# A change to a kernel

A Trainium2 kernel in raw Bass. Each change is traced through the code before it is run; then its result is given, and at the end why.

## The inputs

From the reference program:

~~~python
kernel_name = 'mk_adaln_d2_jaxref_r8_2cc54f'
~~~

The reference program's inputs, by name, type and shape:

~~~text
L0_attn_x: float32 [16, 256, 128]
L0_attn_Wq: float32 [128, 128]
L0_attn_Wv: float32 [128, 128]
L0_attn_Wc: float32 [128, 128]
L0_attn_Wp1: float32 [128, 128]
L0_attn_Wp2: float32 [128, 128]
L0_attn_identity: float32 [128]
L0_ffn_Wqkv: float32 [6, 128, 3072]
L0_ffn_q_scale: float32 [6, 64]
L0_ffn_k_scale: float32 [6, 64]
L0_ffn_Wo: float32 [6, 1024, 128]
L0_ffn_ln_g: float32 [6, 128]
L0_ffn_ln_b: float32 [6, 128]
L0_ffn_W1: float32 [6, 128, 682]
L0_ffn_b1: float32 [6, 682]
L0_ffn_W2: float32 [6, 341, 128]
L0_ffn_b2: float32 [6, 128]
L0_c: float32 [16, 128]
L0_wmod: float32 [128, 768]
L1_attn_wqkv: float32 [128, 144]
L1_attn_bqkv: float32 [144]
L1_attn_w_attn_out: float32 [128, 128]
L1_attn_b_attn_out: float32 [128]
L1_attn_w_in: float32 [128, 512]
L1_attn_conv_w: float32 [256, 4]
L1_attn_conv_b: float32 [256]
L1_attn_w_xproj: float32 [256, 40]
L1_attn_w_dt: float32 [8, 256]
L1_attn_b_dt: float32 [256]
L1_attn_A_log: float32 [256, 16]
L1_attn_Dp: float32 [256]
L1_attn_w_out: float32 [256, 128]
L1_ffn_router_w: float32 [128, 16]
L1_ffn_wg_r: float32 [16, 128, 32]
L1_ffn_wu_r: float32 [16, 128, 32]
L1_ffn_wd_r: float32 [16, 32, 128]
L1_ffn_wg_s: float32 [2, 128, 64]
L1_ffn_wu_s: float32 [2, 128, 64]
L1_ffn_wd_s: float32 [2, 64, 128]
L1_c: float32 [16, 128]
L1_wmod: float32 [128, 768]
~~~

## The kernel

This version passes the check below. Parts that the changes do not touch are left out, as marked.

~~~python
from contextlib import ExitStack
import numpy as np
import concourse.bass as bass
from concourse import mybir
ALU = mybir.AluOpType
ACT = mybir.ActivationFunctionType
AX = mybir.AxisListType
F32 = mybir.dt.float32
BF16 = mybir.dt.bfloat16
P = 128
B = 16
T = 256
TT = T // P
# ... lines 14 to 18 left out
    def sb(self, ctx, name, shape, dt=F32):
        return ctx.enter_context(self.nc.sbuf_tensor(name, shape, dt))
    def ps(self, ctx, name, shape, dt=F32):
        return ctx.enter_context(self.nc.psum_tensor(name, shape, dt))
def sems(nc, ctx, names):
    return [ctx.enter_context(nc.semaphore(n)) for n in names.split()]
# ... lines 25 to 28 left out
    for this, after in zip(ids, ids[1:] + [None]):
# ... lines 30 to 33 left out
def setup_stage(k):
    nc, d = k.nc, k.dram
    with ExitStack() as ctx:
# ... lines 37 to 43 left out
        loaded, exped, siluing, silu_ready, mod_ready, gating, gate_ready = sems(
# ... lines 45 to 54 left out
        def _(act):
            act.wait_ge(loaded, 80)
            nc.scalar.activation(sig[:, :, :], cT[:, :, :], ACT.Exp, scale=-1.0).then_inc(exped, 1)
        @block.vector
        def _(dve):
            dve.wait_ge(exped, 1)
# ... lines 61 to 104 left out
def polar_stage(k):
    nc, d = k.nc, k.dram
    steps = polar_schedule()
    with ExitStack() as ctx:
# ... lines 109 to 114 left out
        G = k.ps(ctx, "polar_G", [P, 512])
# ... lines 116 to 128 left out
        def _(act):
            act.wait_ge(summed, 1)
            nc.scalar.activation(norm[:, :], NN[:, :], ACT.Sqrt).then_inc(normed, 1)
            for n in range(len(steps)):
                act.wait_ge(next_x, n + 1)
                nc.scalar.activation(X[:, :, :], v(XN), ACT.Copy).then_inc(stored, 1)
# ... lines 135 to 178 left out
def rows_stage(k, which, pairs):
    nc = k.nc
    with ExitStack() as ctx:
        row_ps = k.ps(ctx, f"rows{which}_ps", [P, 2, 4, P])
        filled, copied = sems(nc, ctx, f"ro{which}_filled ro{which}_copied")
# ... lines 184 to 186 left out
        def _(pe):
            for f, (source, target, c) in enumerate(fills):
                if f >= 2:
                    pe.wait_ge(copied, f - 1)
# ... lines 191 to 195 left out
        def _(dve):
            for f, (source, target, c) in enumerate(fills):
                dve.wait_ge(filled, f + 1)
                nc.vector.tensor_copy(target[:, c:c + 4, :], row_ps[:, f % 2, :, :]).then_inc(copied, 1)
def modulate_stage(k, which, xhat, scale_row, shift_row):
    nc = k.nc
    G = 4
# ... lines 203 to 213 left out
def residual_stage(k, which, y, gate_row):
    nc = k.nc
    G = 4
# ... lines 217 to 232 left out
def norm_stage(k, which, xhat):
    nc = k.nc
    NG, G = 4, NT // 4
    with ExitStack() as ctx:
# ... lines 237 to 239 left out
        centred, squared, summed, meaned, rooted = sems(
# ... lines 241 to 254 left out
        def _(dve):
            for g in range(NG):
# ... lines 257 to 261 left out
                nc.vector.tensor_tensor(xhat[:, s, :], k.x[:, s, :], mean[:, s].unsqueeze(2).to_broadcast([P, G, P]),
                                        ALU.subtract).then_inc(centred, 1)
                scale_group(dve, g)
        @block.scalar
        def _(act):
            for g in range(NG):
                act.wait_ge(centred, g + 1)
# ... lines 269 to 284 left out
def scan_stage(k, xhat, gate_row):
# ... lines 286 to 297 left out
    at = nup
# ... lines 299 to 307 left out
    with ExitStack() as ctx:
# ... lines 309 to 398 left out
        def _(act):
            nc.scalar.preload_act_table_set('natural_log_exp_and_others')
            for b in range(B):
# ... lines 402 to 407 left out
                nc.scalar.activation(vT[:, b, :], z_ps[:, b % 2, 0:T], ACT.Copy).then_inc(v_stored, 1)
# ... lines 409 to 434 left out
        def _(dve):
# ... lines 436 to 438 left out
            nc.vector.tensor_copy(E[:, 0, :], idn[:, 0:1].to_broadcast([P, B])).then_inc(inited, 1)
# ... lines 440 to 476 left out
DEPTH, HEADS, HD, WIN = 6, 16, 64, 32
INNER = HEADS * HD
FF = int(P * 4 * 2 / 3)
PAIRS = HEADS // 2
NW = T // WIN
WPT = P // WIN
# ... lines 483 to 485 left out
TILES = UNITS * TT
# ... lines 487 to 491 left out
        self.sem, self.n = ctx.enter_context(nc.semaphore(name)), n
    def at(self, u, j):
        return (u + 2) * self.n + j
    def start(self, engine):
        engine.sem_inc(self.sem, 2 * self.n)
class Step:
    def __init__(self, I, k):
        self.I, self.k = I, k
    def tile(self, lag):
# ... lines 501 to 506 stand in the diff
        return not isinstance(self.I, int) or 0 <= self.tile(lag) < TILES
    def has_input(self):
        return self.k % 2 == 1 and (not isinstance(self.I, int) or self.tile(0) < TILES)
    def pair(self):
        return self.I * 2 + (self.k // 4 - 2)
    def has_pair(self):
        return not isinstance(self.I, int) or 0 <= self.pair() < UNITS // 2
    def before(self):
        return Step(self.I, self.k - 1) if self.k else Step(self.I - 1, STEPS8 - 1)
    def fills(self):
        names = []
        if self.k % 4 == 1 and self.has_pair():
            names.append("x")
# ... lines 520 to 530 stand in the diff
    for k in range(STEPS8):
        for name in Step(0, k).fills():
            first[k, name] = count
            count += 1
    start, here, loop = count, 0, {}
    for k in range(STEPS8):
# ... lines 537 to 539 left out
    count, last = start + here * (ROUNDS - 1), {}
# ... lines 541 to 546 left out
def place(step, name):
    if isinstance(step.I, int) and step.I == 0:
        return FIRST_FILLS[step.k, name]
    if isinstance(step.I, int) and step.I == ROUNDS:
        return LAST_FILLS[step.k, name]
    return (step.I - 1) * ROUND_FILLS + (LOOP_START + LOOP_FILLS[step.k, name])
def all_steps(engine, body):
    for k in range(STEPS8):
        body(Step(0, k))
    with engine.Fori(1, ROUNDS) as I:
        for k in range(STEPS8):
            body(Step(I, k))
    for k in range(STEPS8):
        body(Step(ROUNDS, k))
def transformer_stage(k, z):
    nc, d = k.nc, k.dram
    with ExitStack() as ctx:
        sb = lambda name, shape, dt=F32: k.sb(ctx, "tf_" + name, shape, dt)
        Wqkv = sb("Wqkv", [P, 3 * INNER])
        Wo = sb("Wo", [P, PAIRS, P])
        W1 = sb("W1", [P, 2 * FF])
        W2 = sb("W2", [P, 3, P])
        b1 = sb("b1", [P, 6])
        ln_gb = sb("ln_gb", [P, 2])
        eps = sb("eps", [P, 1])
        base = sb("base", [P, 4, TT, HD])
        table = sb("table", [P, 4, TT, HD])
# ... lines 574 to 579 stand in the diff
        qk = sb("qk", [P, TT, 2, INNER])
        rot = sb("rot", [P, 2, INNER])
        sq = sb("sq", [P, 2, INNER])
        ss = sb("ss", [P, TT, 2 * HEADS])
# ... lines 584 to 590 stand in the diff
        hold = sb("hold", [P, TT, PAIRS, 2, HD])
        mx = sb("mx", [P, TT, 2, PAIRS])
        den = sb("den", [P, TT, PAIRS, 2])
        rden = sb("rden", [P, TT, PAIRS, 2])
        z1 = sb("z1", [P, 2, 4, P])
        z2 = sb("z2", [P, 4, P])
# ... lines 597 to 606 left out
        mult = probT[:, :, :, :].rearrange("p t a c -> p (t a c)")[:, 0:DEPTH * 4 * HD]\
            .rearrange("p (l s e) -> p l s e", l=DEPTH, s=4)
        psum = k.ps(ctx, "tf_psum", [P, 8, 512])
        proj, trans, score, mixed = psum[:, 0:2], psum[:, 2:4], psum[:, 4:6], psum[:, 6:8]
        flat2 = lambda x: x.rearrange("p a c -> p (a c)")
        ev = lambda name, n=1: Event(nc, ctx, "tf_" + name, n)
        consts, mults, zeroed, masks_ready, tabled, tables_saved, weights = sems(
            nc, ctx, "tf_consts tf_mults tf_zeroed tf_masks_ready tf_tabled tf_tables_saved tf_weights")
        filled, copied = sems(nc, ctx, "tf_filled tf_copied")
        zu_ready, zr_ready, zsh_ready, z_saved = ev("zu_ready", 48), [ev("zr_ready0", 16), ev("zr_ready1", 16)], \
            ev("zsh_ready", 48), ev("z_saved", 16)
        q_ok, k_ok, v_ok, out_ok, ff_ok = ev("q_ok"), ev("k_ok"), ev("v_ok"), ev("out_ok"), ev("ff_ok")
# ... lines 619 to 625 stand in the diff
            ev(n) for n in "ln_stats ln_moments ln_logged ln_rstd xn_ready".split())
        hidden, gelued, gated, y_done, y_added = ev("hidden", 3), ev("gelued", 3), ev("gated", 3), ev("y_done"), ev("y_added")
        block = ctx.enter_context(nc.Block())
        @block.sync
        def _(sp):
            for e in (zu_ready, zr_ready[0], zr_ready[1], zsh_ready, z_saved, q_ok, k_ok, v_ok, out_ok, ff_ok):
                e.start(sp)
            sp.dma_start(base[:, :, :, :], d["rope"]).then_inc(consts, 16)
            sp.dma_start(mask32[:, :, :], d["local_mask"]).then_inc(consts, 16)
            for l in range(DEPTH):
                sp.dma_start(mult[:, l, :, :], d["rope_scales"][l:l + 1, :, :].to_broadcast([P, 4, HD])).then_inc(mults, 16)
            def load_columns(l, kind):
                sp.dma_start(Wqkv[:, kind * INNER:(kind + 1) * INNER],
                             d["Wqkv_split"][l, :, kind * INNER:(kind + 1) * INNER]).then_inc(weights, 16)
# ... lines 640 to 656 left out
            def shift_output(U, unit):
                g, s = unit // 2, unit % 2 * 2
                sp.wait_ge(z_added.sem, z_added.at(U * 2 + 1, 1))
# ... lines 660 to 689 left out
            def unit(G, i, later, pair, change=None, layer=None, first=False):
                nonlocal loads
                U, J = G * 4 + i, G * 2 + (i // 2 - 2)
                if later is not None:
                    sp.wait_ge(filled, place(Step(G, 2 * i + 1), "input") + 1)
                    load_input(later)
                if change == "qk":
                    sp.wait_ge(roped.sem, roped.at(U * 2 + 1, 1))
                    load_columns(layer, 0)
                    load_table(layer, 0)
                    loads += 2
                    sp.wait_ge(weights, 16 * loads)
                sp.sem_inc(q_ok.sem, 1)
                if change == "qk":
                    sp.wait_ge(roped.sem, roped.at(U * 2 + 1, 2))
                    load_columns(layer, 1)
                    load_table(layer, 1)
                    loads += 2
# ... lines 708 to 714 stand in the diff
                if not (first and i == 0):
                    sp.sem_inc(v_ok.sem, 1)
                if pair is not None:
                    save_pair(pair, J)
                    if change == "ff":
                        load_ff_weights(layer)
                        loads += 4
                        sp.wait_ge(weights, 16 * loads)
                    sp.sem_inc(ff_ok.sem, 1)
# ... lines 724 to 732 left out
            for l in range(DEPTH):
                G = l * 4
                for i in range(4):
                    change = {0: "v", 1: "out", 3: "ff"}.get(i) if l else None
                    pair = (i + B - 5) // 2 if i % 2 and l else None
# ... lines 738 to 757 left out
        def _(pool):
            for e in (added, normed, prob_ready):
                e.start(pool)
            nc.gpsimd.memset(xsT[:, :, 0:WIN], 0.0).then_inc(zeroed, 1)
# ... lines 762 to 764 left out
            nc.gpsimd.memset(kT[:, :, 0:WIN], 0.0).then_inc(zeroed, 1)
# ... lines 766 to 771 left out
            def normalise(step, kind):
# ... lines 773 to 776 left out
                nc.gpsimd.tensor_tensor(v, v, rn[:, t, HEADS * kind:HEADS * (kind + 1)].unsqueeze(2)
                                        .to_broadcast([P, HEADS, HD]), ALU.mult).then_inc(normed.sem, 1)
            def weigh(step):
                tau, t = step.tile(2), step.t(2)
                pool.wait_ge(den_inv.sem, den_inv.at(tau, 1))
                v = prob[:, t, :, :, :]
                nc.gpsimd.tensor_tensor(v, v, rden[:, t, :, :].unsqueeze(3).to_broadcast([P, PAIRS, 2, HD]), ALU.mult)\
                    .then_inc(prob_ready.sem, 1)
            def body(step):
# ... lines 786 to 791 left out
                if step.has(2):
# ... lines 793 to 795 left out
        def _(pe):
            for e in (projected, v_done, scored, pv_done, out_done, hidden, y_done):
                e.start(pe)
            def turn(count, source):
                for j in range(count):
                    last = nc.tensor.transpose(flat2(trans)[:, j * P:(j + 1) * P], source(j), k.ident[:, :])
                return last
            def turn_input(F, U):
                pe.wait_ge(zu_ready.sem, zu_ready.at(U, 48))
                pe.wait_ge(copied, F + 1)
                turn(TT, lambda t: zu[:, t, :]).then_inc(filled, 1)
            def project(step, kind):
                tau, t = step.tile(0), step.t(0)
# ... lines 809 to 835 stand in the diff
                pe.wait_ge(normed.sem, normed.at(step.tile(1), kind + 1))
                pe.wait_ge(copied, place(step, "k" if kind else "q") + 1)
                turn(PAIRS, lambda j: qk[:, t, kind, j * P:(j + 1) * P]).then_inc(filled, 1)
# ... lines 839 to 845 stand in the diff
                for pair in range(PAIRS):
                    for w in range(WPT):
# ... lines 848 to 856 stand in the diff
                t = step.t(3)
                pe.wait_ge(prob_ready.sem, prob_ready.at(step.tile(3), 1))
                pe.wait_ge(copied, place(step, "p") + 1)
                turn(PAIRS, lambda j: prob[:, t, j, :, :].rearrange("p b e -> p (b e)")).then_inc(filled, 1)
# ... lines 861 to 877 stand in the diff
                if not last.has_pair():
                    return
                if last.k % 4 == 1:
                    pe.wait_ge(gated.sem, gated.at(last.pair(), 1))
                elif last.k % 4 == 2:
                    pe.wait_ge(gated.sem, gated.at(last.pair(), 3))
                elif last.k % 4 == 3:
                    pe.wait_ge(y_added.sem, y_added.at(last.pair(), 1))
            def output(step):
                tau, t = step.tile(4), step.t(4)
                pe.wait_ge(o_copied.sem, o_copied.at(tau, 1))
                if t == 0:
                    pe.wait_ge(out_ok.sem, out_ok.at(step.I * 4 + (step.k // 2 - 2), 1))
                mixed_free(step)
                for pair in range(PAIRS):
                    last = nc.tensor.matmul(mixed[:, 0, 0:P], oT[:, t, pair, :], Wo[:, pair, :],
                                            start=(pair == 0), stop=(pair == PAIRS - 1))
                last.then_inc(out_done.sem, 1)
            def turn_xn(step):
                pe.wait_ge(xn_ready.sem, xn_ready.at(step.pair(), 1))
                pe.wait_ge(copied, place(step, "x") + 1)
                turn(4, lambda j: xn[:, j, :]).then_inc(filled, 1)
            def widen(step, j):
                J = step.pair()
                c, m = FF_BLOCKS[j]
                if j == 0:
                    pe.wait_ge(copied, place(step, "x") + 2)
# ... lines 905 to 907 left out
                if step.has(3):
                    pe.wait_ge(o_copied.sem, o_copied.at(step.tile(3), 1))
                elif step.has(4):
                    pe.wait_ge(z_added.sem, z_added.at(step.tile(4), 1))
                for bank, side in ((0, FF), (1, 0)):
                    last = nc.tensor.matmul(mixed[0:m, bank, :], W1[:, side + c:side + c + m], xnT[:, :],
                                            start=True, stop=True)
                last.then_inc(hidden.sem, 1)
            def narrow(step):
                J = step.pair()
                pe.wait_ge(gated.sem, gated.at(J, 3))
                if step.has(3):
                    pe.wait_ge(o_copied.sem, o_copied.at(step.tile(3), 1))
                elif step.has(4):
                    pe.wait_ge(z_added.sem, z_added.at(step.tile(4), 1))
                for s in range(4):
                    for j, (c, m) in enumerate(FF_BLOCKS):
                        m = m + (j == 2)
                        last = nc.tensor.matmul(mixed[:, 0, s * P:(s + 1) * P], hT[0:m, j, s * P:(s + 1) * P],
                                                W2[0:m, j, :], start=(j == 0), stop=(j == 2))
                last.then_inc(y_done.sem, 1)
            def body(step):
# ... lines 930 to 939 stand in the diff
                    output(step)
                if step.has(0):
                    project(step, 1)
                if step.has(1):
# ... lines 944 to 953 stand in the diff
                    widen(step, 0)
                elif ff == 2:
# ... lines 956 to 967 stand in the diff
        @block.scalar
        def _(act):
            for e in (squared, logged, rn_ready, v_kept, exped, o_copied, ln_logged, ln_rstd, gelued):
                e.start(act)
            act.sem_inc(copied, 1)
            act.wait_ge(zeroed, 5)
            def copy_input(F, slot):
                act.wait_ge(filled, F + 1)
                nc.scalar.activation(xsT[:, slot, WIN:WIN + T], trans[:, 0, 0:T], ACT.Copy).then_inc(copied, 1)
            def square(step, kind):
                act.wait_ge(roped.sem, roped.at(step.tile(0), kind + 1))
                act.wait_ge(summed.sem, summed.at(step.tile(1), kind + 1))
                nc.scalar.activation(sq[:, kind, :], flat2(proj), ACT.Square).then_inc(squared.sem, 1)
            def inverse_norm(step):
                tau, t = step.tile(0), step.t(0)
                act.wait_ge(clamped.sem, clamped.at(tau, 1))
# ... lines 984 to 993 stand in the diff
                src = flat2(trans).rearrange("p (a c) -> p a c", a=PAIRS)
                dst = kT[:, :, WIN + t * P:WIN + (t + 1) * P] if kind else qT[:, t, :, :]
                nc.scalar.activation(dst, src, ACT.Copy).then_inc(copied, 1)
            def exponential(step):
                t = step.t(2)
                act.wait_ge(centred.sem, centred.at(step.tile(2), 1))
                x = prob[:, t, :, :, :].rearrange("p a b e -> p (a b e)")
                nc.scalar.activation(x, x, ACT.Exp, scale=QK_SCALE).then_inc(exped.sem, 1)
            def copy_probs(step):
                act.wait_ge(filled, place(step, "p") + 1)
                nc.scalar.activation(probT[:, step.t(3), :, :], flat2(trans).rearrange("p (a c) -> p a c", a=PAIRS),
                                     ACT.Copy).then_inc(copied, 1)
            def keep_out(step):
                act.wait_ge(pv_done.sem, pv_done.at(step.tile(3), 1))
                nc.scalar.activation(oT[:, step.t(3), :, :], flat2(mixed).rearrange("p (a c) -> p a c", a=PAIRS),
                                     ACT.Copy).then_inc(o_copied.sem, 1)
            def inverse_deviation(J):
                act.wait_ge(ln_moments.sem, ln_moments.at(J, 1))
                nc.scalar.activation(rstd[:, :], moments[:, :, 1], ACT.Ln, bias=eps[:, 0:1]).then_inc(ln_logged.sem, 1)
                act.wait_ge(ln_logged.sem, ln_logged.at(J, 1))
                nc.scalar.activation(rstd[:, :], rstd[:, :], ACT.Exp, scale=-0.5).then_inc(ln_rstd.sem, 1)
            def copy_xn(step):
                act.wait_ge(filled, place(step, "x") + 1)
                act.wait_ge(ff_ok.sem, ff_ok.at(step.pair(), 1))
                nc.scalar.activation(xnT[:, :], trans[:, 0, :], ACT.Identity, scale=ln_gb[:, 0:1], bias=ln_gb[:, 1:2])\
                    .then_inc(copied, 1)
            def gelu(J, j):
                m = FF_BLOCKS[j][1]
                act.wait_ge(hidden.sem, hidden.at(J, j + 1))
                nc.scalar.activation(gel[0:m, j % 2, :], mixed[0:m, 0, :], ACT.Gelu, bias=b1[0:m, 3 + j:4 + j])\
                    .then_inc(gelued.sem, 1)
            def body(step):
                ff = step.k % 4 if step.has_pair() else None
                if ff is not None and ff in (2, 3):
# ... lines 1028 to 1051 stand in the diff
                    inverse_norm(step)
                if ff == 1:
# ... lines 1054 to 1061 stand in the diff
            copy_input(0, 0)
            all_steps(act, body)
        @block.vector
        def _(dve):
            for e in (roped, summed, clamped, maxed, centred, den_sum, den_inv, z_added, ln_stats, ln_moments,
                      xn_ready, gated, y_added):
                e.start(dve)
            dve.wait_ge(consts, 32)
# ... lines 1070 to 1075 stand in the diff
                nc.vector.tensor_tensor(target[:, l % 4 * 512:(l % 4 + 1) * 512].rearrange("p (s t e) -> p s t e", s=4, t=TT),
                                        base[:, :, :, :], mult[:, l, :, :].unsqueeze(2).to_broadcast([P, 4, TT, HD]),
                                        ALU.mult).then_inc(tabled, 1)
            def rope(step, kind):
                tau, t = step.tile(0), step.t(0)
                dve.wait_ge(projected.sem, projected.at(tau, kind + 1))
                if step.before().has(1):
                    dve.wait_ge(filled, place(step.before(), "k" if kind else "q") + 1)
                v = flat2(proj).rearrange("p (h e) -> p h e", e=HD)
                cos = table[:, 2 * kind, t:t + 1, :].to_broadcast([P, HEADS, HD])
                nc.vector.tensor_tensor(qk[:, t, kind, :].rearrange("p (h e) -> p h e", e=HD), v, cos, ALU.mult)
                dve.wait_ge(added.sem, added.at(tau - 1, kind + 1))
                swapped = flat2(proj).rearrange("p (h a e) -> p h a e", a=2, e=HD // 2)[:, :, ::-1, :]
                sin = table[:, 2 * kind + 1, t:t + 1, :].to_broadcast([P, HEADS, HD]).rearrange("p h (a e) -> p h a e", a=2)
# ... lines 1090 to 1097 left out
            def clamp(step):
                tau, t = step.tile(0), step.t(0)
                dve.wait_ge(summed.sem, summed.at(tau, 2))
                nc.vector.tensor_scalar(ss[:, t, :], ss[:, t, :], 1e-24, None, ALU.max).then_inc(clamped.sem, 1)
            def centre(step):
                tau, t = step.tile(2), step.t(2)
                dve.wait_ge(scored.sem, scored.at(tau, 1))
                s = score.rearrange("p b (a e) -> p b a e", e=HD)
                nc.vector.tensor_reduce(mx[:, t, :, :], s, AX.X, ALU.max).then_inc(maxed.sem, 1)
                dve.wait_ge(maxed.sem, maxed.at(tau, 1))
                nc.vector.tensor_tensor(prob[:, t, :, :, :].rearrange("p a b e -> p b a e"), s,
                                        mx[:, t, :, :].unsqueeze(3).to_broadcast([P, 2, PAIRS, HD]), ALU.subtract)\
                    .then_inc(centred.sem, 1)
            def denominator(step):
                tau, t = step.tile(2), step.t(2)
                dve.wait_ge(exped.sem, exped.at(tau, 1))
                nc.vector.tensor_reduce(den[:, t, :, :], prob[:, t, :, :, :], AX.X, ALU.add).then_inc(den_sum.sem, 1)
                dve.wait_ge(den_sum.sem, den_sum.at(tau, 1))
                nc.vector.reciprocal(rden[:, t, :, :], den[:, t, :, :]).then_inc(den_inv.sem, 1)
            def add_output(step):
                tau, t, unit = step.tile(4), step.t(4), step.unit(4)
                g, s = unit // 2, unit % 2 * 2 + t
                dve.wait_ge(out_done.sem, out_done.at(tau, 1))
                if t == 0:
                    e = zr_ready[unit % 2]
                    dve.wait_ge(e.sem, e.at(step.I * 2 + (step.k // 2 - 2 - unit % 2) // 2, 16))
                if s == 0:
                    dve.wait_ge(y_added.sem, y_added.at(step.I * 2 + (step.k - 4) // 4 - 2, 1))
                nc.vector.tensor_tensor(z1[:, g, s, :], mixed[:, 0, 0:P], zr[:, unit % 2, t, :], ALU.add)\
                    .then_inc(z_added.sem, 1)
# ... lines 1128 to 1154 left out
            def body(step):
                ff = step.k % 4 if step.has_pair() else None
# ... lines 1157 to 1196 left out
def mqa_stage(k, h):
    nc, d = k.nc, k.dram
    NC = S_CHUNKS
    with ExitStack() as ctx:
        sb = lambda name, shape, dt=F32: k.sb(ctx, "mq_" + name, shape, dt)
# ... lines 1202 to 1206 left out
        mask = sb("mask", [P, 2, 512], BF16)
        identb = sb("identb", [P, P], BF16)
        hu = sb("hu", [P, 2, TT, P])
        hT = sb("hT", [P, T])
        qT = sb("qT", [P, 2, T])
# ... lines 1212 to 1215 left out
        probT = sb("probT", [P, 2, 4, P])
# ... lines 1217 to 1222 left out
        score, turned, outp = psum[:, 0:2], psum[:, 2:4], psum[:, 4:6]
        front_ps, back_ps = psum[:, 6], psum[:, 7]
        ev = lambda name, n=1: Event(nc, ctx, "mq_" + name, n)
# ... lines 1226 to 1229 left out
        scored, maxed, centred, exped, t_filled, t_copied, out_done, out_copied = (
            ev(n, NC) for n in "scored maxed centred exped t_filled t_copied out_done out_copied".split())
        back, inverted, o_ready, o_turned, oT_ready, y_done, y_added = (
# ... lines 1233 to 1262 left out
        def _(pe):
# ... lines 1264 to 1284 left out
            def scores(u, p, c):
                t, h0, n, keys = chunk_of(c)
                if c == 0:
                    pe.wait_ge(k_spread.sem, k_spread.at(u, 1))
                pe.wait_ge(centred.sem, centred.at(u, c - 1))
                nc.tensor.matmul(score[:, c % 2, :], identb[:, :], mask[:, t, :], start=True, stop=False,
                                 skip_group_check=True)
                nc.tensor.matmul(score[:, c % 2, :], qT[:, p, t * P:(t + 1) * P], kblk[:, p, h0:h0 + n, 0:keys],
                                 start=False, stop=True, skip_group_check=True).then_inc(scored.sem, 1)
            def turn(u, c):
                pe.wait_ge(exped.sem, exped.at(u, c + 1))
# ... lines 1296 to 1300 left out
            def attend(u, p, c):
                t, h0, n, keys = chunk_of(c)
                pe.wait_ge(t_copied.sem, t_copied.at(u, c + 1))
                pe.wait_ge(out_copied.sem, out_copied.at(u, c - 1))
                blocks = keys // P
                for j in range(blocks):
                    last = nc.tensor.matmul(outp[0:QD + 1, c % 2, 0:n * P], V1[:, p, j, :],
                                            probT[:, c % 2, j:4:blocks, :], start=(j == 0), stop=(j == blocks - 1))
                last.then_inc(out_done.sem, 1)
            def output(u, t):
# ... lines 1311 to 1315 left out
                last.then_inc(back.sem, 1)
# ... lines 1317 to 1338 left out
        def _(act):
# ... lines 1340 to 1343 left out
            def front(u, p):
                act.wait_ge(hT_filled.sem, hT_filled.at(u, 1))
                nc.scalar.activation(hT[:, :], front_ps[:, 0:T], ACT.Copy).then_inc(hT_ready.sem, 1)
# ... lines 1347 to 1351 left out
                nc.scalar.activation(V1[:, p, :, 0:QD], front_ps[:, 0:TT * QD].rearrange("p (t e) -> p t e", t=TT),
                                     ACT.Copy).then_inc(v_ready.sem, 1)
            def exponential(u, c):
                act.wait_ge(centred.sem, centred.at(u, c + 1))
                nc.scalar.activation(prob[:, c % 2, :], prob[:, c % 2, :], ACT.Exp, scale=float(QD) ** -0.5)\
                    .then_inc(exped.sem, 1)
            def copy_turned(u, c):
                act.wait_ge(t_filled.sem, t_filled.at(u, c + 1))
                act.wait_ge(out_done.sem, out_done.at(u, c - 1))
                nc.scalar.activation(probT[:, c % 2, :, :], turned[:, c % 2, :].rearrange("p (a c) -> p a c", a=4),
                                     ACT.Copy).then_inc(t_copied.sem, 1)
            def copy_out(u, c):
                t, h0, n, keys = chunk_of(c)
                act.wait_ge(out_done.sem, out_done.at(u, c + 1))
                act.wait_ge(back.sem, back.at(u - 1, t + 1))
# ... lines 1367 to 1369 left out
            def output(u, t):
                act.wait_ge(o_turned.sem, o_turned.at(u, t + 1))
                nc.scalar.activation(oT[:, :], back_ps[:, 256:256 + P], ACT.Copy).then_inc(oT_ready.sem, 1)
# ... lines 1373 to 1388 left out
        def _(dve):
# ... lines 1390 to 1392 left out
            nc.vector.tensor_copy(mask[:, 0, :].rearrange("p (a c) -> p a c", a=4),
                                  causal32[:, :].unsqueeze(1).to_broadcast([P, 4, P])).then_inc(masked, 1)
# ... lines 1395 to 1398 left out
            nc.vector.tensor_copy(identb[:, :], k.ident[:, :]).then_inc(masked, 1)
            def centre(u, c):
                t, h0, n, keys = chunk_of(c)
                dve.wait_ge(scored.sem, scored.at(u, c + 1))
                s = score[:, c % 2, :].rearrange("p (a c) -> p a c", a=n)
                nc.vector.tensor_reduce(mx[:, c % 2, 0:n], s, AX.X, ALU.max).then_inc(maxed.sem, 1)
                dve.wait_ge(t_filled.sem, t_filled.at(u, c - 1))
                dve.wait_ge(maxed.sem, maxed.at(u, c + 1))
                nc.vector.tensor_tensor(prob[:, c % 2, :].rearrange("p (a c) -> p a c", a=n), s,
                                        mx[:, c % 2, 0:n].unsqueeze(2).to_broadcast([P, n, keys]), ALU.subtract)\
                    .then_inc(centred.sem, 1)
            def output(u, t):
                dve.wait_ge(back.sem, back.at(u, t + 1))
                heads = back_ps[:, 0:QH * (QD + 1)].rearrange("p (n e) -> p n e", e=QD + 1)
                nc.vector.reciprocal(rden[:, :].unsqueeze(2), heads[:, :, QD:QD + 1]).then_inc(inverted.sem, 1)
# ... lines 1414 to 1427 left out
DI, DS, DC, DR = 2 * P, 16, 4, P // 16
NB = DI // P
STEPS = DS // 2
def mamba_stage(k, h):
    nc, d = k.nc, k.dram
    with ExitStack() as ctx:
        sb = lambda name, shape, dt=F32: k.sb(ctx, "mb_" + name, shape, dt)
# ... lines 1435 to 1452 left out
        split = sb("split", [3 * 2 * DS, 2, T], BF16)
# ... lines 1454 to 1466 left out
        ev = lambda name, n=1: Event(nc, ctx, "mb_" + name, n)
# ... lines 1468 to 1495 left out
        def _(pool):
# ... lines 1497 to 1502 left out
            def split_bc(u, p):
# ... lines 1504 to 1506 left out
                nc.gpsimd.tensor_tensor(split[0:n, p, :], bc[:, :], zeros[:, :], ALU.add).then_inc(splitting.sem, 1)
# ... lines 1508 to 1535 left out
        def _(pe):
# ... lines 1537 to 1576 left out
            def add_states(u, m):
# ... lines 1578 to 1580 left out
                for j in range(2):
                    last = nc.tensor.matmul(y_ps[:, :], k.ident[:, :], read[:, m % 2, j, :, :],
                                            start=(m == 0 and j == 0), stop=(m == STEPS - 1 and j == 1),
                                            skip_group_check=True)
                last.then_inc(summed.sem, 1)
            def output(u):
# ... lines 1587 to 1592 left out
                last.then_inc(out_done.sem, 1)
# ... lines 1594 to 1608 left out
        def _(act):
# ... lines 1610 to 1614 left out
            def front_a(u, p):
                act.wait_ge(turned.sem, turned.at(u, 1))
                nc.scalar.activation(x1T[:, :], fa[:, 0:T], ACT.Copy).then_inc(x1_ready.sem, 1)
# ... lines 1618 to 1628 left out
            def front_b(u, p):
# ... lines 1630 to 1632 left out
                nc.scalar.activation(dt[:, :], fa[0:DR, T:2 * T], ACT.Copy).then_inc(small_ready.sem, 1)
# ... lines 1634 to 1654 left out
            def copy_c(u, m):
                act.wait_ge(C_done.sem, C_done.at(u, m + 1))
                act.wait_ge(weighted.sem, weighted.at(u, m - 1))
                nc.scalar.activation(Csb[:, m % 2, :, :], Cps[:, m % 2, :].rearrange("p (j t) -> p j t", j=2),
                                     ACT.Copy).then_inc(C_ready.sem, 1)
# ... lines 1660 to 1672 left out
        def _(dve):
# ... lines 1674 to 1715 left out
            def finish(u, p):
                dve.wait_ge(summed.sem, summed.at(u, STEPS))
                dve.wait_ge(out_done.sem, out_done.at(u - 1, 1))
# ... lines 1719 to 1725 left out
            def add_output(u):
                for t in range(TT):
                    dve.wait_ge(out_done.sem, out_done.at(u, 1))
# ... lines 1729 to 1745 left out
def moe_stage(k, h, gate_row):
    nc, d = k.nc, k.dram
    NR = NE * MR
    with ExitStack() as ctx:
        sb = lambda name, shape, dt=F32: k.sb(ctx, "me_" + name, shape, dt)
# ... lines 1751 to 1765 left out
        one = sb("one", [P, 2, NE])
# ... lines 1767 to 1772 left out
        ev = lambda name, n=TT: Event(nc, ctx, "me_" + name, n)
# ... lines 1774 to 1840 left out
        def _(act):
            for e in (hT_ready, exped, silued, hid_copied):
                e.start(act)
            def copy_turned(u, p):
                act.wait_ge(turned.sem, turned.at(u, 1))
                act.wait_ge(up_done.sem, up_done.at(u - 2, TT))
                nc.scalar.activation(hT[:, p, :], tr_ps[:, 0:T], ACT.Copy).then_inc(hT_ready.sem, 1)
            def route(u, t):
                act.wait_ge(nmax_ready.sem, nmax_ready.at(u, t + 1))
                nc.scalar.activation(prob[:, t, :], r_ps[:, 0:NE], ACT.Exp, bias=nmax[:, t:t + 1],
                                     accum_out=tot[:, t:t + 1]).then_inc(exped.sem, 1)
# ... lines 1852 to 1855 left out
            def copy_hidden(u, t):
                act.wait_ge(hid_turned.sem, hid_turned.at(u, t + 1))
                nc.scalar.activation(hidT[:, t, 0:4, :], t_ps.rearrange("p (a c) -> p a c", a=4), ACT.Copy)
                nc.scalar.activation(hidT[:, t, 4, :], y_ps[:, P:2 * P], ACT.Copy).then_inc(hid_copied.sem, 1)
# ... lines 1860 to 1871 left out
        def _(dve):
# ... lines 1873 to 1876 left out
            def route(u, t):
# ... lines 1878 to 1880 left out
                dve.wait_ge(exped.sem, exped.at(u, t + 1))
# ... lines 1882 to 2001 left out
def shape_constants():
    f = np.float32
    half = np.arange(0, HD, 2, dtype=f)
    inv_freq = f(1.0) / np.power(f(10000.0), half / f(HD))
    tok = np.arange(T, dtype=f)
    freqs = tok[:, None] * inv_freq[None, :]
    base_scale = (half + f(0.4 * HD)) / f(1.4 * HD)
    scale = np.power(base_scale[None, :], ((tok - f(T // 2)) / f(WIN // 2))[:, None])
    cos, sin = np.cos(freqs), np.sin(freqs)
    both = lambda x, y: np.concatenate([x, y], axis=1)
    inv = f(1.0) / scale
    rope = np.stack([both(cos * scale, cos * scale), both(-sin * scale, sin * scale),
                     both(cos * inv, cos * inv), both(-sin * inv, sin * inv)])
    rope = rope.reshape(4, TT, P, HD).transpose(2, 0, 1, 3).astype(f)
    i = np.arange(P)[:, None] % WIN
    j = np.arange(2 * WIN)[None, :]
# ... lines 2018 to 2023 stand in the diff
    numbers = np.tile(np.arange(NE, dtype=f), (P, 1))
    return {"ident": np.eye(P, dtype=f), "rope": rope, "local_mask": local, "causal_mask": causal,
            "head_mask": heads, "select": select, "expert_numbers": numbers}
def kernel(**inputs):
    import concourse.bacc as _bacc
    from concourse.bass_utils import run_bass_kernel_spmd as _run
    nc = _bacc.Bacc("TRN2", target_bir_lowering=False, num_devices=1)
    a = {name: np.asarray(value) for name, value in inputs.items()}
    arrays = {}
    arrays["L0_attn_x"] = a["L0_attn_x"]
    arrays["cT"] = np.stack([a["L0_c"].T, a["L1_c"].T], axis=1)
# ... lines 2035 to 2074 left out
~~~

## The check

Each version is built for the chip and then run in the instruction-level simulator with its race detector on. The run must end, and the outputs must be finite and agree with the reference within bounds. A version can fail by a data race, a semaphore race, a deadlock, NaN or inf, wrong values, a read of memory that it has not written, or a refusal by the build. The simulator fills memory that was never written with NaN and refuses most reads of bytes that still belong to an earlier tile.

## Change 1, to the kernel above

~~~diff
--- before.py
+++ after.py
@@ -501,6 +501,8 @@
         return self.I * STEPS8 + (self.k - lag)
     def t(self, lag):
         return (self.k - lag) % TT
+    def v_slot(self, lag):
+        return (self.k - lag) % 4
     def unit(self, lag):
         return (self.k - lag) % STEPS8 // TT
     def has(self, lag):
@@ -520,11 +522,9 @@
         if self.has(3):
             names.append("p")
         if self.has(1):
-            names.append("q")
+            names += ["q", "k"]
         if self.has_input():
             names.append("input")
-        if self.has(1):
-            names.append("k")
         return names
 def fill_tables():
     count, first = 1, {}
@@ -574,6 +574,7 @@
         mask32 = sb("mask32", [P, TT, HD])
         mask = sb("mask", [P, TT, HD], BF16)
         identb = sb("identb", [P, P], BF16)
+        zerob = sb("zerob", [P, P], BF16)
         zu = sb("zu", [P, TT, P])
         zr = sb("zr", [P, 2, TT, P])
         xsT = sb("xsT", [P, 4, WIN + T])
@@ -584,7 +585,7 @@
         rn = sb("rn", [P, TT, 2 * HEADS])
         qT = sb("qT", [P, TT, PAIRS, P])
         kT = sb("kT", [P, PAIRS, WIN + T])
-        V = sb("V", [P, TT, WPT, PAIRS, HD])
+        V = sb("V", [P, 4, WPT // 2, PAIRS, HD])
         prob = sb("prob", [P, TT, PAIRS, 2, HD])
         probT = sb("probT", [P, TT, PAIRS, P])
         oT = sb("oT", [P, TT, PAIRS, P])
@@ -619,7 +620,7 @@
         projected, squared, roped, summed, added, normed = (
             ev(n, 2) for n in "projected squared roped summed added normed".split())
         clamped, logged, rn_ready = (ev(n) for n in "clamped logged rn_ready".split())
-        v_done, v_kept = ev("v_done", 2), ev("v_kept", 2)
+        v_done, v_kept = ev("v_done"), ev("v_kept")
         scored, maxed, centred, exped, den_sum, den_inv, prob_ready, pv_done, o_copied, out_done, z_added = (
             ev(n) for n in "scored maxed centred exped den_sum den_inv prob_ready pv_done o_copied out_done z_added".split())
         ln_stats, ln_moments, ln_logged, ln_rstd, xn_ready = (
@@ -708,7 +709,7 @@
                     sp.wait_ge(weights, 16 * loads)
                 sp.sem_inc(k_ok.sem, 1)
                 if change == "v":
-                    sp.wait_ge(v_done.sem, v_done.at(U * 2 - 1, 2))
+                    sp.wait_ge(v_done.sem, v_done.at(U * 2 - 1, 1))
                     load_columns(layer, 2)
                     loads += 1
                     sp.wait_ge(weights, 16 * loads)
@@ -809,27 +810,26 @@
                 if t == 0:
                     e = k_ok if kind else q_ok
                     pe.wait_ge(e.sem, e.at(step.I * 4 + step.k // 2, 1))
+                    if kind == 0 and not (isinstance(step.I, int) and tau == 0):
+                        pe.wait_ge(copied, place(step.before(), "input") + 2)
                 pe.wait_ge(squared.sem, squared.at(tau, kind))
                 for half in range(2):
                     c = kind * INNER + half * 512
                     last = nc.tensor.matmul(proj[:, half, :], xsT[:, step.unit(0), WIN + t * P:WIN + (t + 1) * P],
                                             Wqkv[:, c:c + 512], start=True, stop=True)
                 last.then_inc(projected.sem, 1)
-            def project_v(step, part):
+            def project_v(step):
                 tau, t = step.tile(2), step.t(2)
-                if part == 0:
-                    if t == 0:
-                        pe.wait_ge(v_ok.sem, v_ok.at(step.I * 4 + (step.k // 2 - 1), 1))
-                    pe.wait_ge(centred.sem, centred.at(tau, 1))
-                else:
-                    pe.wait_ge(v_kept.sem, v_kept.at(tau, 1))
-                for j in range(2):
-                    w = t * WPT + 2 * part + j
+                if t == 0:
+                    pe.wait_ge(v_ok.sem, v_ok.at(step.I * 4 + (step.k // 2 - 1), 1))
+                pe.wait_ge(centred.sem, centred.at(tau, 1))
+                for m in range(2):
                     for odd in range(2):
-                        c = 2 * INNER + odd * 512
-                        last = nc.tensor.matmul(score[64 * odd:64 * odd + 64, j, :],
-                                                xsT[:, step.unit(2), w * WIN:w * WIN + 2 * WIN], Wqkv[:, c:c + 512],
-                                                start=True, stop=True)
+                        for parity in range(2):
+                            x = WIN + t * P + (2 * m + parity) * WIN
+                            r, c = 64 * odd + 32 * parity, 2 * INNER + odd * 512
+                            last = nc.tensor.matmul(score[r:r + 32, m, :], xsT[:, step.unit(2), x:x + WIN], Wqkv[:, c:c + 512],
+                                                    start=True, stop=True)
                 last.then_inc(v_done.sem, 1)
             def turn_part(step, kind):
                 t = step.t(1)
@@ -839,7 +839,7 @@
             def scores(step):
                 tau, t = step.tile(2), step.t(2)
                 pe.wait_ge(copied, place(step.before(), "k") + 2)
-                pe.wait_ge(v_kept.sem, v_kept.at(tau - 1, 2))
+                pe.wait_ge(v_kept.sem, v_kept.at(tau - 1, 1))
                 for odd in range(2):
                     nc.tensor.matmul(score[:, odd, :], identb[:, :], mask[:, t:t + 1, :].to_broadcast([P, PAIRS, HD]),
                                      start=True, stop=False, skip_group_check=True)
@@ -848,9 +848,11 @@
                         for odd in range(2):
                             r = slice(64 * odd, 64 * odd + 64)
                             at = t * P + w * WIN
+                            keys = kT[r, pair, at:at + 2 * WIN].rearrange("p (b j) -> p b j", b=2)
+                            if w % 2 == 0:
+                                keys = keys[:, ::-1, :]
                             last = nc.tensor.matmul(score[w * WIN:(w + 1) * WIN, odd, pair * HD:(pair + 1) * HD],
-                                                    qT[r, t, pair, w * WIN:(w + 1) * WIN],
-                                                    kT[r, pair, at:at + 2 * WIN],
+                                                    qT[r, t, pair, w * WIN:(w + 1) * WIN], keys,
                                                     start=False, stop=True, skip_group_check=True)
                 last.then_inc(scored.sem, 1)
             def turn_probs(step):
@@ -861,17 +863,28 @@
             def attend(step):
                 tau, t = step.tile(3), step.t(3)
                 pe.wait_ge(copied, place(step, "p") + 2)
-                pe.wait_ge(v_kept.sem, v_kept.at(tau, 2))
+                pe.wait_ge(v_kept.sem, v_kept.at(tau, 1))
                 pe.wait_ge(z_added.sem, z_added.at(tau - 1, 1))
-                nc.tensor.matmul(mixed[:, 0, 0:1], identb[:, :], identb[:, 0:1], start=True, stop=True)
-                for j in range(PAIRS // 2):
-                    for w in range(WPT):
-                        for half in range(2):
-                            for odd in range(2):
-                                r, c, pair = slice(64 * odd, 64 * odd + 64), slice(64 * half, 64 * half + 64), j + 4 * half
-                                last = nc.tensor.matmul(mixed[c, odd, j * P + w * WIN:j * P + (w + 1) * WIN],
-                                                        V[r, t, w, pair, :], probT[r, t, pair, w * WIN:(w + 1) * WIN],
-                                                        start=True, stop=True)
+                for odd in range(2):
+                    nc.tensor.matmul(mixed[:, odd, :], zerob[:, :], mask[:, :, :].unsqueeze(1).to_broadcast([P, 4, TT, HD]),
+                                     start=True, stop=False, skip_group_check=True)
+                windows = [[(0, 0), (2, 0)], [(1, 0), (3, 0)] + ([(3, 1)] if t else [])]
+                for parity in range(2):
+                    for j in range(PAIRS // 2):
+                        for v, back in windows[parity]:
+                            lo, hi = (0, WIN) if back else (v * WIN, min(v + 2, WPT) * WIN)
+                            for half in range(2):
+                                for odd in range(2):
+                                    r = slice(64 * odd + 32 * parity, 64 * odd + 32 * parity + 32)
+                                    pair = j + 4 * half
+                                    last = nc.tensor.matmul(mixed[64 * half:64 * half + 64, odd, j * P + lo:j * P + hi],
+                                                            V[r, step.v_slot(3 + back), v // 2, pair, :],
+                                                            probT[r, t, pair, lo:hi],
+                                                            start=False, stop=True, skip_group_check=True)
+                    if parity == 0:
+                        for odd in range(2):
+                            nc.tensor.matmul(mixed[:, odd, 0:1], zerob[:, :], identb[:, 0:1],
+                                             start=False, stop=True, skip_group_check=True)
                 last.then_inc(pv_done.sem, 1)
             def mixed_free(step):
                 last = step.before()
@@ -930,10 +943,10 @@
                 ff = step.k % 4 if step.has_pair() else None
                 if step.has(0):
                     project(step, 0)
+                if ff == 1:
+                    turn_xn(step)
                 if step.has(2):
                     scores(step)
-                if ff == 1:
-                    turn_xn(step)
                 if step.has(3):
                     turn_probs(step)
                 if step.has(4):
@@ -944,10 +957,6 @@
                     turn_part(step, 0)
                 if step.has(3):
                     attend(step)
-                if step.has_input():
-                    turn_input(place(step, "input"), step.I * 4 + (step.k // 2 + 1))
-                if step.has(2):
-                    project_v(step, 0)
                 if step.has(1):
                     turn_part(step, 1)
                 if ff == 1:
@@ -956,12 +965,14 @@
                     widen(step, 1)
                 elif ff == 3:
                     narrow(step)
+                if step.has_input():
+                    turn_input(place(step, "input"), step.I * 4 + (step.k // 2 + 1))
                 if step.has(2):
-                    project_v(step, 1)
+                    project_v(step)
                 if ff == 2:
                     widen(step, 2)
             pe.wait_ge(zeroed, 5)
-            pe.wait_ge(masks_ready, 3)
+            pe.wait_ge(masks_ready, 4)
             turn_input(0, 0)
             pe.wait_ge(copied, 2)
             all_steps(pe, body)
@@ -984,10 +995,10 @@
                 nc.scalar.activation(rn[:, t, :], ss[:, t, :], ACT.Ln).then_inc(logged.sem, 1)
                 act.wait_ge(logged.sem, logged.at(tau, 1))
                 nc.scalar.activation(rn[:, t, :], rn[:, t, :], ACT.Exp, scale=-0.5).then_inc(rn_ready.sem, 1)
-            def keep_v(step, part):
-                act.wait_ge(v_done.sem, v_done.at(step.tile(2), part + 1))
-                nc.scalar.activation(V[:, step.t(2), 2 * part:2 * part + 2, :, :].rearrange("p w a e -> p (w a e)"),
-                                     flat2(score), ACT.Copy).then_inc(v_kept.sem, 1)
+            def keep_v(step):
+                act.wait_ge(v_done.sem, v_done.at(step.tile(2), 1))
+                nc.scalar.activation(V[:, step.v_slot(2), :, :, :].rearrange("p m a e -> p (m a e)"), flat2(score), ACT.Copy)\
+                    .then_inc(v_kept.sem, 1)
             def copy_part(step, kind):
                 t = step.t(1)
                 act.wait_ge(filled, place(step, "k" if kind else "q") + 1)
@@ -1028,24 +1039,20 @@
                     nc.scalar.preload_act_table_set('natural_log_exp_and_others')
                 if ff == 0:
                     inverse_deviation(step.pair())
+                elif ff == 1:
+                    copy_xn(step)
                 if step.has(0):
                     square(step, 0)
-                if ff == 1:
-                    copy_xn(step)
                 if step.has(3):
                     copy_probs(step)
                 if step.has(2):
                     exponential(step)
                 if step.has(1):
                     copy_part(step, 0)
-                if step.has_input():
-                    copy_input(place(step, "input"), (step.k // 2 + 1) % 4)
+                if step.has(0):
+                    square(step, 1)
                 if step.has(3):
                     keep_out(step)
-                if step.has(0):
-                    square(step, 1)
-                if step.has(2):
-                    keep_v(step, 0)
                 if step.has(1):
                     copy_part(step, 1)
                 if step.has(0):
@@ -1054,8 +1061,10 @@
                     gelu(step.pair(), 0)
                 elif ff == 2:
                     gelu(step.pair(), 1)
+                if step.has_input():
+                    copy_input(place(step, "input"), (step.k // 2 + 1) % 4)
                 if step.has(2):
-                    keep_v(step, 1)
+                    keep_v(step)
                 if ff == 2:
                     gelu(step.pair(), 2)
             nc.scalar.preload_act_table_set('natural_log_exp_and_others')
@@ -1070,6 +1079,7 @@
             nc.vector.tensor_copy(mask[:, :, :], mask32[:, :, :]).then_inc(masks_ready, 1)
             nc.vector.tensor_copy(identb[:, :], k.ident[:, :]).then_inc(masks_ready, 1)
             nc.vector.memset(eps[:, :], LN_EPS).then_inc(masks_ready, 1)
+            nc.vector.memset(zerob[:, :], 0.0).then_inc(masks_ready, 1)
             dve.wait_ge(mults, 16 * DEPTH)
             for l in range(DEPTH):
                 target = (hold if l < 4 else prob)[:, :, :, :, :].rearrange("p t a b e -> p (t a b e)")
@@ -2018,6 +2028,8 @@
     open_ = (j - WIN <= i) & (i <= j)
     first = open_ & ((np.arange(P)[:, None] >= WIN) | (j >= WIN))
     local = np.stack([np.where(first, 0, MASKED), np.where(open_, 0, MASKED)], axis=1).astype(f)
+    even = (np.arange(P) // WIN % 2 == 0)[:, None, None]
+    local = np.where(even, np.roll(local, WIN, axis=2), local)
     causal = np.where(np.arange(P)[None, :] <= np.arange(P)[:, None], 0, MASKED).astype(f)
     heads = (np.arange(P)[:, None] // QD == np.arange(QH)[None, :]).astype(f)
     select = np.tile(np.eye(2 * DS, dtype=f), (3, 1))
~~~

### Trace

1. The hunks, in order.
   - `Step`: adds `v_slot`, (k-lag)%4. `fills`: per-step order becomes x, p, q, k, input.
   - New bf16 `zerob` (256 B per partition). `V` becomes `[P, 4, WPT // 2, PAIRS, HD]`.
   - `v_done` and `v_kept` go from n=2 to n=1; the SP wait becomes `at(U * 2 - 1, 1)`.
   - `project`: a wait on the previous step's input fill. `project_v`: one part, eight 32-column matmuls into both `score` banks.
   - `scores`: keys block-swapped for even windows. `attend`: zeroing matmuls, then K=32 accumulating matmuls into `mixed`.
   - PE body: `turn_xn` moves before `scores`; `turn_input` and `project_v` move late. `masks_ready` count becomes 4.
   - ACT: one `keep_v`; `copy_xn`, `square(1)`, `copy_input` and `keep_v` move.
   - DVE: a `zerob` memset. Host: `local` is rolled for even windows.

2. Fill order. PE in a full step issues `turn_xn`, `turn_probs`, `turn_part 0`, `turn_part 1`, `turn_input`: x, p, q, k, input. ACT runs `copy_xn`, `copy_probs`, `copy_part 0`, `copy_part 1`, `copy_input`. Both match `names += ["q", "k"]` followed by "input". Fill 0 is the initial input and `copied` starts at 1, so fill F is copied when `copied` reaches F+2.

3. Does `place(step.before(), "input") + 2` go wrong at the loop edge? For Step(I,0), `before()` is Step(I-1,7); with I=1 the formula gives LOOP_START - ROUND_FILLS + LOOP_FILLS[7,"input"]. Input is the last fill of step 7, so this is LOOP_START-1. In the first round step 7 also ends with input at index LOOP_START-1. Equal. The "k" index used by `scores` is one lower in both. Inside a round k is even and `before()` is odd, so the key exists. Tile 0 is exempt and covered by `pe.wait_ge(copied, 2)`. The new wait is needed because the k copy now precedes the input copy, and it covers the read of `xsT`.

4. Key layout. For query window w, `kT[..., at:at+2*WIN]` holds windows w-1 and w. For even w the blocks are swapped, so columns 0-31 are window w (even) and 32-63 are w-1 (odd). For odd w, columns 0-31 are w-1 (even) and 32-63 are w (odd). Column half therefore equals key-window parity. The host mask rolls the last axis by 32 of 64 for rows whose window is even, which is the same swap. `even` is [128,1,1] against [128,2,64], which broadcasts.

5. V layout. `project_v` puts window 2m+parity, head group `odd`, on rows 64*odd+32*parity of bank m. The largest x is 32+128+96=256, ending at 288=WIN+T. All four quadrants of both banks are written before `keep_v` reads 1024 columns into `V[:, slot]`, also 2*8*64=1024.

6. `attend`. Transposed probabilities sit on rows 64*odd+e, so rows 64*odd+32*parity match V's rows. v=0 serves queries 0-63, v=2 serves 64-127, v=1 serves 32-95, v=3 serves 96-127, and for t=1 the previous tile's v=3 serves 0-31. Each query window gets its own and the preceding window. For t=0, window 0's predecessor is masked, so omitting it is right. `v_slot(4)` is the preceding tile's slot.

7. Zeroing. Does 0 times the mask give NaN? `scores` already multiplies identity zeros by MASKED, so MASKED is finite in a working kernel. The `[P,4,TT,HD]` broadcast has 512 columns, one bank. `start=True` clears that bank's bits and then sets them for all quadrants and columns, so the partials add as the Trainium skill's PSUM page describes. `zerob` is written by DVE before the fourth `masks_ready`, and PE waits for 4.

8. Row-tile collisions. The PSUM page says writes from different row tiles into one bank and quadrant collide. Parity 0 uses rows 0 for bank 0 and 64 for bank 1; parity 1 uses 32 and 96. Each bank sees one row tile per parity. Between parities a K=128 matmul over all row groups, `zerob` with `identb[:, 0:1]`, goes to each bank and adds zero to column 0. It needs every row group, so it separates the two sets; the initial zeroing is K=128 too. Rows at 96 are a new operand start; the TensorE page of the Trainium skill lists 0/32/64/96 as tile positions.

9. V slot reuse. `keep_v` for tile τ at step τ+2 overwrites τ-4's slot. Its last reader is `attend` of τ-3, at step τ. ACT has by then passed `keep_out` of τ-1 on `pv_done`, after that attend. `attend` waits `v_kept.at(tau, 1)`, and the back slot was kept one tile earlier.

10. Semaphore counts. With n=1, `at(u,1)` is u+3 after a start of 2. `scores` at tau 0 waits `at(-1,1)`=2, already met. One increment per tile on each. `score` is overwritten by `project_v` only after `centred`, and by the next `scores` only after `v_kept`. SP's wait for v_done of tile 2U-1 completes at step 2U+1, while `v_ok` is first needed at step 2U+2.

11. Deadlock through the moves. `turn_xn` before `scores` needs `xn_ready`, and ACT `copy_xn` now precedes `square(0)`. If DVE made xn after `centre` of the same step, PE and DVE would block. DVE's body order is left out. The printed ACT side shows `inverse_deviation` at the head of the ff==0 step, one step earlier, so the rstd input is available early and no printed line closes a cycle. `ff_ok` for a pair follows the save of the preceding one, whose narrow is two steps earlier.

12. Other moves. `square(1)` before `keep_out` needs `roped`, whose `projected` comes from `project(step,1)`, issued before `attend`. `turn_input` after widen waits for k's copy, and ACT performs that and `gelu` before `copy_input`. In ff==2, widen 2 and gelu 2 still come last on both engines. Copy and Identity are filler functions of every table set, so their moves add no table hazard.

13. `mixed` reuse. The zeroing touches both banks after `z_added.at(tau - 1, 1)`, and `output` in the same step passed `mixed_free` and `o_copied`. Column coverage in each bank is 4*128 for both halves, so nothing unwritten is copied. V stays 16 KiB per partition; the growth is 256 B.

14. Weighing. No certain fault was found. The riskiest new access is the accumulation by two row tiles into one `mixed` bank, closed by the full-height `zerob` matmuls between parities. The remaining doubt is the unseen DVE order around `xn_ready`, then acceptance of row start 96. The forecast is a pass.

Verdict before the run: it passes the check (chance of passing: 77 in 100).

### Result

The version failed with a data race.

~~~text
PsumBankConflict: PSUM bank conflict (core 0): PE WRITE(tf_psum) and the earlier PE WRITE(tf_psum) both use PSUM bank 6, partitions 0-31, and nothing orders them: the earlier instruction is PE instruction #585 and engine PE is only synchronized with PE instructions through #544. PSUM collision: two Tensor Engine matmuls from different row tiles (stationary operands at SBUF partitions 0 and 32, tiling mode 32x64) write the same PSUM bank quadrant (partitions 0-63 and 0-63) without ordering. The PE array runs different row tiles of one tiling mode concurrently; on trn2 this is NRT error 1004 (PSUM_COLLISION) at 4 or more fp32 columns per matmul and silently wrong sums at 1-2 columns.
Prior Instruction I-4614 :  PE Matmult out=[dt.float32@tf_psum_set+3520:[[4096, 64], [1, 64]]] in=[dt.float32@tf_probT_set+448:[[2048, 32], [1, 64]], dt.float32@tf_V_set+704:[[4096, 32], [1, 64]]] start_tensor_calc=False stop_tensor_calc=True tile_size=(32, 64) tile_position=(0, 0) 
Current Instruction I-4620 :  PE Matmult out=[dt.float32@tf_psum_set+3104:[[4096, 64], [1, 64]]] in=[dt.float32@tf_probT_set+65568:[[2048, 32], [1, 64]], dt.float32@tf_V_set+131072:[[4096, 32], [1, 64]]] start_tensor_calc=False stop_tensor_calc=True tile_size=(32, 64) tile_position=(32, 0) 
~~~

## Trying a fix

The message names two writes to PSUM bank 6, partitions 0-31, from row tiles (0, 0) and (32, 0). Offset 3520 is 3072 + 3 * 128 + 64: `attend`, parity 0, j=3, v=2, half 0, odd 0. Offset 3104 is 3072 + 32: parity 1, j=0, v=1. Between I-4614 and I-4620 lie three row-tile matmuls and the two K=128 `zerob` matmuls. Those carry no semaphore, so PE stays synchronized only through #544. The added `r = slice(64 * odd + 32 * parity, ...)` sends both row tiles into one bank. A repair must make PE wait for the completion of parity 0; matmuls complete in program order, so its last one can signal. The switch of parity is the only such switch inside `attend`; `scores` keeps one 64-row tile per bank.

~~~diff
--- before.py
+++ after.py
@@ -621,5 +621,5 @@
             ev(n, 2) for n in "projected squared roped summed added normed".split())
         clamped, logged, rn_ready = (ev(n) for n in "clamped logged rn_ready".split())
-        v_done, v_kept = ev("v_done"), ev("v_kept")
+        v_done, v_kept, pv_half = ev("v_done"), ev("v_kept"), ev("pv_half")
         scored, maxed, centred, exped, den_sum, den_inv, prob_ready, pv_done, o_copied, out_done, z_added = (
             ev(n) for n in "scored maxed centred exped den_sum den_inv prob_ready pv_done o_copied out_done z_added".split())
@@ -796,5 +796,5 @@
         @block.tensor
         def _(pe):
-            for e in (projected, v_done, scored, pv_done, out_done, hidden, y_done):
+            for e in (projected, v_done, scored, pv_half, pv_done, out_done, hidden, y_done):
                 e.start(pe)
             def turn(count, source):
@@ -883,7 +883,6 @@
                                                             start=False, stop=True, skip_group_check=True)
                     if parity == 0:
-                        for odd in range(2):
-                            nc.tensor.matmul(mixed[:, odd, 0:1], zerob[:, :], identb[:, 0:1],
-                                             start=False, stop=True, skip_group_check=True)
+                        last.then_inc(pv_half.sem, 1)
+                        pe.wait_ge(pv_half.sem, pv_half.at(tau, 1))
                 last.then_inc(pv_done.sem, 1)
             def mixed_free(step):
~~~

The last parity 0 matmul raises `pv_half`, and PE waits for `at(tau, 1)`, which is 3 for tau 0 after a start of 2, one increment per tile. Every later write from rows 32 or 96 is then ordered behind rows 0 and 64. The wait depends only on an earlier PE instruction, so it cannot block. One semaphore more is needed. The order of the left-out DVE body around `xn_ready` may still hide a deadlock. Chance of passing: 82 in 100.

The patched version passed the check.

The run confirms that waiting on `pv_half` between the parities removes the reported conflict, and that the forecast's doubt about the left-out DVE order did not come true; the patched version was not run on a chip. The patch cures the fault. It lets no parity 1 matmul start before those of parity 0 have completed, and drops the two separating `zerob` matmuls; no run tested that removal alone. The try says that a repair must make PE wait, which is too strict: giving each row tile its own bank would also keep the rule, though the partial sums would then have to be added afterwards.

## Why change 1 failed

The deciding rule, in the message and on the Trainium skill's PSUM page, is that different row tiles of one tiling mode may not write one bank quadrant without software synchronization. In the earlier kernel, `attend` took rows from `64 * odd` and wrote bank `odd`, so its row-tiled matmuls gave each bank one row tile.

On a chip, unsynchronized row tiles of one tiling mode that write one bank quadrant give error 1004 or wrong sums. Whether the full-height matmul between them would prevent that was not run.

The trace in hindsight. Step 8 found the hazard and both row tiles, then closed it with "It needs every row group, so it separates the two sets". It assumed that an intervening K=128 matmul orders the 32-row matmuls before and after it. The PSUM page leaves synchronization between row tiles to software, and program order of matmuls did not satisfy the checker.

The `attend` of the failing version has no `wait_ge` between parity 0 and parity 1, and no increment before `last.then_inc(pv_done.sem, 1)` at its end. That absence was visible before the run. Step 14 repeated the mistake by calling the hazard closed by the `zerob` matmuls, and doubted the DVE order instead; the patched version passed with that order unchanged. The address and count arithmetic of steps 5, 6, 9 and 10 holds.

To carry over. When a change lets matmuls on different row tiles of one tiling mode write one PSUM bank quadrant, whether they accumulate or not, look for a wait on the first tile's completion before the second writes; do not count an intervening full-height matmul as that wait.
